# A change to a kernel

A Trainium2 kernel in Tile for eight cores. Each change is traced through the code before it is run; then its result is given, and at the end why.

## The inputs

From the reference program:

~~~python
kernel_name = 'mk_flamingo_gated_d1_seqx_r8_8a1ce5'
~~~

The reference program's inputs, by name, type and shape, before any split over the cores:

~~~text
x: bfloat16 [128, 64, 128]
ctx_1024: bfloat16 [128, 64, 128]
g_xattn: bfloat16 [1]
g_ffn: bfloat16 [1]
L0_xattn_Wq: bfloat16 [128, 128]
L0_xattn_Wk: bfloat16 [128, 128]
L0_xattn_Wv: bfloat16 [128, 128]
L0_xattn_Wp: bfloat16 [128, 128]
L0_xattn_bp: bfloat16 [128]
L0_ffn_gate_kernel: bfloat16 [128, 8]
L0_ffn_w0_kernel: bfloat16 [8, 128, 256]
L0_ffn_w1_kernel: bfloat16 [8, 128, 256]
L0_ffn_wo_kernel: bfloat16 [8, 256, 128]
~~~

## The kernel

This version passes the check below. Parts that the changes do not touch are left out, as marked.

~~~python
import numpy as np
import ml_dtypes
from concourse import mybir
F32 = mybir.dt.float32
BF16 = mybir.dt.bfloat16
AF = mybir.ActivationFunctionType
OP = mybir.AluOpType
AX = mybir.AxisListType
NE = 8
def input_shard_spec():
    eight = ("core_a", "core_b", "hbm")
    return {"x": (eight, None, None), "ctx_1024": (eight, None, None)}
def _consts():
    pos = np.arange(64, dtype=np.float64)
    theta = 1.0 / 10000.0 ** (2.0 * np.arange(64) / 128.0)
    ang = pos[:, None] * theta[None, :]
    c = np.repeat(np.cos(ang), 2, axis=1)
    s = np.repeat(np.sin(ang), 2, axis=1)
    s[:, 0::2] *= -1.0
    feat = np.stack([c.T, s.T], axis=1).reshape(128, 128)
    tok = np.tile(np.stack([c, s], axis=1).reshape(64, 256), (2, 1))
    mask = np.zeros((128, 4, 64))
    for p in range(128):
        mask[p, (p % 32) // 8, :] = 1.0
    mask = np.ascontiguousarray(mask.reshape(128, 256).astype(ml_dtypes.bfloat16)).view(np.float32)
    f32 = np.concatenate([mask, feat, tok], axis=1).astype(np.float32)
    sel = np.zeros((128, 8, 128))
    for n in range(8):
        sel[n, n, :] = 1.0
    eye = np.eye(128)
    cen = (eye - 1.0 / 128.0).astype(ml_dtypes.bfloat16)
    return eye.astype(ml_dtypes.bfloat16), cen, sel.reshape(128, 1024).astype(ml_dtypes.bfloat16), f32
BIAS = (18500, 14700, 3000, 900)
ABIAS = (5900, 1500, 5100, 5800)
PBIAS = (27000, -900, 2700, 24600)
VBIAS = (10400, 2500, 3600, 2800)
WARM = 1.6
FILL = 0.0
RATE = 1.0
OWED = 200
CREDIT = 600
FILL_TO = 8000
KP = (0, 1, 2)
VP = (0, 1, 2, 3)
PB = {(0, 3), (0, 4), (0, 6), (0, 7), (1, 1), (1, 2), (1, 3), (2, 1), (2, 4), (2, 5), (2, 6), (3, 3)}
ENGINES = ("PE", "ACT", "DVE", "POOL", "SP")
LIMIT = {"s": 3, "a": 2, "b": 2, "o": 1, "gl": 4, "prod": 4, "xs": 3, "h1s": 3}
SAB = ("s", "a", "b")
class _Plan:
    def __init__(self):
        self.ops, self.writer, self.readers, self.kind, self.release = [], {}, {}, {}, {}
        self.bias, self.now_bias, self.warm, self.cols = [], 0, WARM, []
    def val(self, name, *kinds):
        self.kind[name] = kinds
    def at(self, name, t):
        self.release[name] = t
    def op(self, engines, fn, r=(), w=(), lat=0, heavy=0, cols=None):
        self.bias.append(self.now_bias)
        k = len(self.ops)
        engines = dict(engines)
        self.cols.append(cols if cols is not None else 1.2 * engines.get("PE", 0))
        if self.warm and "PE" in engines:
            engines["PE"] = int(engines["PE"] / self.warm)
        self.ops.append((engines, fn, tuple(r), tuple(w), lat, heavy))
        for n in r:
            self.readers.setdefault(n, []).append(k)
        for n in w:
            self.writer.setdefault(n, []).append(k)
    @staticmethod
    def gap(a, b):
        if a == b:
            return 0 if a == "PE" else 60
        return 205 if a == "PE" else 155
    def run(self, noise=None):
        n = len(self.ops)
        preds = [set() for _ in range(n)]
# ... lines 77 to 102 left out
        live, frees = set(), []
        wait = [len(p) for p in preds]
        ready = []
        def arrive(k):
            t = max([self.release.get(x, 0) for x in self.ops[k][2]], default=0)
            ready.append((k, t))
# ... lines 109 to 165 left out
        return starts
    def emit(self, starts, filler, until):
        last, owed = 0, 0.0
        for t, k, e in starts:
            if e == "PE" and t < until:
                owed += RATE * (t - last)
                n = max(0, int((t - last) / 66 + FILL) if t > 6000 else int((t - last - 60) / 130))
                n = max(n, int((owed - OWED) / 128)) if t > 6000 else n
                filler(n)
                owed -= 128 * n
            self.ops[k][1](e)
            if e == "PE":
                c = self.ops[k][0][e]
                owed = max(owed + RATE * c - self.cols[k], -CREDIT)
                last = t + c
def kernel(tc, ins, outs):
    nc = tc.nc
    out = outs[0]
    eye_np, cen_np, sel_np, f32_np = _consts()
    c_eye = nc.inline_tensor(eye_np, name="c_eye")
    c_cen = nc.inline_tensor(cen_np, name="c_cen")
    c_sel = nc.inline_tensor(sel_np, name="c_sel")
    c_f32 = nc.inline_tensor(f32_np, name="c_f32")
    NF = f32_np.shape[1]
    xv = ins["x"][:, :, :].flatten_outer_dims().rearrange("(h g p i) e -> h p g (i e)", h=2, g=2, i=2)
    cv = ins["ctx_1024"][:, :, :].flatten_outer_dims().rearrange("(h g p i) e -> h p g (i e)", h=2, g=2, i=2)
    with (
        tc.sbuf_pool(name="const", bufs=1) as cp,
        tc.sbuf_pool(name="act", bufs=1) as ap_,
        tc.sbuf_pool(name="work", bufs=4) as wk,
        tc.psum_pool(name="ps_s", bufs=3) as pss,
        tc.psum_pool(name="ps_a", bufs=2) as psa,
        tc.psum_pool(name="ps_b", bufs=2) as psb,
        tc.psum_pool(name="ps_o", bufs=1) as pso,
    ):
        x_in = [cp.tile([128, 4, 128], BF16, name=f"x_in{h}") for h in range(2)]
        ctx_in = [cp.tile([128, 4, 128], BF16, name=f"ctx_in{h}") for h in range(2)]
        ident = cp.tile([128, 128], BF16, name="ident")
        cen = cp.tile([128, 128], BF16, name="cen")
        sel8 = cp.tile([128, 8, 128], BF16, name="sel8")
        cf = cp.tile([128, NF], F32, name="cf")
        wload = [cp.tile([128, 128], BF16, name=f"wload{i}") for i in range(4)]
        gsc = cp.tile([128, 2], BF16, name="gsc")
        bpl = cp.tile([1, 128], BF16, name="bpl")
        gate = cp.tile([128, 8], BF16, name="gate")
        w0 = cp.tile([128, 8, 256], BF16, name="w0")
        w1 = cp.tile([128, 8, 256], BF16, name="w1")
        wo = cp.tile([128, 8, 2, 128], BF16, name="wo")
        gi = lambda t: t[:].rearrange("p (g i) e -> p g (i e)", i=2)
        nc.sync.dma_start(out=gi(x_in[0]), in_=xv[0])
        nc.scalar.dma_start(out=gi(ctx_in[0]), in_=cv[0])
        nc.sync.dma_start(out=ident[:], in_=c_eye[:, :])
        nc.scalar.dma_start(out=wload[1][:], in_=ins["L0_xattn_Wk"][:, :])
        nc.sync.dma_start(out=wload[0][:], in_=ins["L0_xattn_Wq"][:, :])
        nc.scalar.dma_start(out=cf[:, 0:256], in_=c_f32[:, 0:256])
        nc.sync.dma_start(out=wload[2][:], in_=ins["L0_xattn_Wv"][:, :])
        nc.scalar.preload_act_table_set("exp_and_others")
        nc.sync.dma_start(out=cf[:, 256:512], in_=c_f32[:, 256:512])
        nc.sync.dma_start(out=gi(ctx_in[1]), in_=cv[1])
        nc.sync.dma_start(out=gi(x_in[1]), in_=xv[1])
        nc.sync.dma_start(out=gsc[:, 0:1], in_=ins["g_xattn"][:].unsqueeze(0).to_broadcast([128, 1]))
        nc.sync.dma_start(out=gsc[:, 1:2], in_=ins["g_ffn"][:].unsqueeze(0).to_broadcast([128, 1]))
        nc.sync.dma_start(out=wload[3][:], in_=ins["L0_xattn_Wp"][:, :])
        nc.sync.dma_start(out=gate[:], in_=ins["L0_ffn_gate_kernel"][:, :])
        nc.sync.dma_start(out=cen[:], in_=c_cen[:, :])
        nc.sync.dma_start(out=bpl[:], in_=ins["L0_xattn_bp"][:].unsqueeze(0))
        nc.sync.dma_start(out=sel8[:].rearrange("p n m -> p (n m)"), in_=c_sel[:, :])
        nc.sync.dma_start(out=w0[:], in_=ins["L0_ffn_w0_kernel"][:, :, :].rearrange("n e h -> e n h"))
        nc.sync.dma_start(out=w1[:], in_=ins["L0_ffn_w1_kernel"][:, :, :].rearrange("n e h -> e n h"))
        nc.sync.dma_start(
            out=wo[:].rearrange("p n c e -> p n (c e)"),
            in_=ins["L0_ffn_wo_kernel"][:, :, :].rearrange("n (p c) e -> p n (c e)", c=2))
# ... lines 238 to 240 left out
        ones1 = cp.tile([2, 128], BF16, name="ones1")
        mhalf = cp.tile([128, 4], F32, name="mhalf")
        vflat = [ap_.tile([128, 576], BF16, name=f"vblk{h}") for h in range(4)]
        vblk = [v[:].rearrange("p (a b c d) -> p a b c d", a=2, b=16, c=2) for v in vflat]
        th = cp.tile([128, 2], F32, name="th")
        thh = cp.tile([128, 1], F32, name="thh")
        Q4 = range(4)
        qt = lambda nm, shp, dt: [ap_.tile(shp, dt, name=f"{nm}{q}") for q in Q4]
        xT = qt("xT", [128, 256], BF16)
        xn = qt("xn", [128, 2, 128], BF16)
        xnT = qt("xnT", [128, 2, 128], BF16)
        qT = qt("qT", [128, 256], BF16)
        ctxT = qt("ctxT", [128, 256], BF16)
        kk = qt("kk", [128, 2, 256], BF16)
        vv = qt("vv", [128, 2, 2, 128], BF16)
        vvs = qt("vvs", [128, 2, 2, 128], BF16)
        kks = qt("kks", [128, 2, 256], BF16)
        qexp = qt("qexp", [128, 4, 4, 64], BF16)
        kT = qt("kT", [128, 256], BF16)
        pts = [[ap_.tile([128, 2, 2, 4, 64], BF16, name=f"pt{q}_{g}") for g in range(2)] for q in Q4]
        rec_all = ap_.tile([128, 4, 16, 2], F32, name="rec")
        rec = [rec_all[:, q] for q in Q4]
        okay = [ap_.tile([128, 128], BF16, name=f"okay{i}") for i in range(2)]
        pay = [ap_.tile([128, 256 + 2 * (q == 0)], BF16, name=f"pay{q}") for q in Q4]
        res = [t[:, 0:256].rearrange("p (i e) -> p i e", i=2) for t in pay]
        every = [ap_.tile([128, 8, 256 + 2 * (q == 0)], BF16, name=f"every{q}") for q in Q4]
        again = qt("again", [128, 8, 256], BF16)
        onec = cp.tile([128, 1], BF16, name="onec")
        cnt = ap_.tile([1, 1], F32, name="cnt")
        bad = ap_.tile([1, 1], mybir.dt.int32, name="bad")
        attn = qt("attn", [128, 2, 128], BF16)
        aT = qt("aT", [128, 256], BF16)
        x1 = qt("x1", [128, 2, 128], F32)
        x2 = qt("x2", [128, 2, 128], BF16)
        x2T = qt("x2T", [128, 256], BF16)
        wTr = qt("wTr", [128, 256], BF16)
        wB = qt("wB", [128, 8, 256], BF16)
        st1, st2 = qt("st1", [128, 2, 6], F32), qt("st2", [128, 2, 6], F32)
        mv1, mv2 = qt("mv1", [128, 2, 2], F32), qt("mv2", [128, 2, 2], F32)
        ve1, ve2 = qt("ve1", [128, 2], F32), qt("ve2", [128, 2], F32)
        rs1, rs2 = qt("rs1", [128, 2], F32), qt("rs2", [128, 2], F32)
        top, ss = qt("top", [128, 2, 8], F32), qt("ss", [128, 2, 1], F32)
        uu, sel, tt = qt("uu", [128, 2, 8], F32), qt("sel", [128, 2, 8], F32), qt("tt", [128, 2, 8], F32)
        ww = qt("ww", [128, 2, 128], BF16)
        wd = [nc.dram_tensor(f"wd{q}", [8, 256], BF16) for q in Q4]
        wall = [cp.tile([128, 128], BF16, name=f"wall{i}") for i in range(3)]
        wallv = cp.tile([128, 256], BF16, name="wallv")
        gcc = cp.tile([128, 2, 8], BF16, name="gcc")
        gc_f = cp.tile([128, 8], F32, name="gc_f")
        wpg_f = cp.tile([128, 8], F32, name="wpg_f")
        wpr = cp.tile([128, 136], BF16, name="wpr")
        wpg_lo = cp.tile([128, 8], BF16, name="wpg_lo")
        idg = cp.tile([128, 136], BF16, name="idg")
        bpr = cp.tile([2, 136], BF16, name="bpr")
        bps = cp.tile([1, 128], BF16, name="bps")
        bpc = cp.tile([128, 2], BF16, name="bpc")
        bg = cp.tile([2, 8], F32, name="bg")
        plan = _Plan()
        EN_ = {"DVE": nc.vector, "POOL": nc.gpsimd}
        op, val, at = plan.op, plan.val, plan.at
        T = {}
        pools = {"s": pss, "a": psa, "b": psb, "o": pso}
        def bank(name, shape, dt):
            if name not in T:
                (k,) = plan.kind[name]
                T[name] = pools[k].tile(shape, dt, name=k)
            return T[name]
        def work(name, shape, dt):
            if name not in T:
                T[name] = wk.tile(shape, dt, name=plan.kind[name][0])
            return T[name]
        def copy(e, out, in_):
            if e == "ACT":
                return nc.scalar.copy(out, in_)
            return nc.vector.tensor_copy(out=out, in_=in_)
        def vset(q):
            nc.vector.memset(vflat[q][:].bitcast(F32), 0.0)
            for b in range(2):
                nc.vector.memset(vblk[q][64 * b : 64 * b + 64, :, :, b, 8:9], 1.0)
        sw = lambda a: a.rearrange("p (m t) -> p m t", t=2)
        xt = lambda src, q: [src[q // 2][:, 2 * (q % 2) + i, :] for i in range(2)]
        def transp(name, srcs):
            p = bank(name, [128, 2, 128], BF16)
            for i, s in enumerate(srcs):
                nc.tensor.transpose(p[0 : s.free_size(), i, :], s, ident[:])
        def wtr(i):
            nc.tensor.transpose(bank(f"ptw{i}", [128, 2, 128], BF16)[:, 0, :], wload[i][:], ident[:])
        for nm, t in (("inx01", 11020), ("ident", 11700), ("ctx01", 11600), ("Wk", 12050), ("Wq", 12300), ("cfa", 12800),
                      ("Wv", 13000), ("cfb", 13600), ("ctx23", 14000), ("inx23", 14400), ("g", 14800), ("Wp", 15300),
                      ("gate", 15600), ("cen", 16100), ("bpl", 16300), ("sel8", 16700), ("w0", 18600), ("w1", 20200), ("wo", 21800)):
            at(nm, t - 8700)
        xs_ = {0: "inx01", 1: "inx01", 2: "inx23", 3: "inx23"}
        cs_ = {0: "ctx01", 1: "ctx01", 2: "ctx23", 3: "ctx23"}
        for q in Q4:
            op({"DVE": 350}, lambda e, q=q: vset(q), w=[f"vset{q}"])
        def ev(name, n):
            return {"ACT": int(51 + 0.833 * n), "DVE": int(66 + 0.52 * n)}
        val("ptw0", "s", "a", "b"), val("ptw1", "s", "a", "b"), val("ptw2", "s", "a", "b"), val("ptw3", "s", "a", "b")
        op({"PE": 107}, lambda e: wtr(1), r=["Wk", "ident"], w=["ptw1"])
        def f(e):
            p = T["ptw1"][:, 0, :]
            copy(e, wall[1][:], p)
            for t in range(2):
                copy(e, sw(wall[2][:])[:, :, t], sw(p)[:, :, 1 - t])
        op({"ACT": 370, "DVE": 393}, f, r=["ptw1"], w=["wallk"])
        op({"PE": 107}, lambda e: wtr(0), r=["Wq", "ident"], w=["ptw0"])
        op(ev("", 128), lambda e: copy(e, wall[0][:], T["ptw0"][:, 0, :]), r=["ptw0"], w=["wallq"])
        op({"PE": 107}, lambda e: wtr(2), r=["Wv", "ident"], w=["ptw2"])
        def f(e):
            p = T["ptw2"][:, 0, :]
            copy(e, wallv[:, 0:128], p)
            for t in range(2):
                copy(e, sw(wallv[:, 128:256])[:, :, t], sw(p)[:, :, 1 - t])
        op({"ACT": 370, "DVE": 393}, f, r=["ptw2"], w=["wallv"])
        def f(e):
            nc.scalar.activation(th[:], gsc[:], AF.Tanh)
            nc.scalar.mul(thh[:], th[:, 1:2], 0.5)
        op({"ACT": 300}, f, r=["g"], w=["th"])
        op({"PE": 107}, lambda e: wtr(3), r=["Wp", "ident"], w=["ptw3"])
        def f(e):
            if e == "ACT":
                nc.scalar.mul(wpr[:, 0:128], T["ptw3"][:, 0, :], th[:, 0:1])
            else:
                nc.vector.tensor_scalar(out=wpr[:, 0:128], in0=T["ptw3"][:, 0, :], scalar1=th[:, 0:1], scalar2=None, op0=OP.mult)
        op({"ACT": 251, "DVE": 200}, f, r=["ptw3", "th"], w=["wpr"])
        val("pg", "s"), val("pg2", "s"), val("pb1", "s"), val("pb2", "s")
        op({"PE": 30}, lambda e: nc.tensor.matmul(bank("pg", [128, 8], F32)[:], lhsT=cen[:], rhs=gate[:], start=True, stop=True),
           r=["cen", "gate"], w=["pg"])
        def f(e):
            nc.vector.tensor_copy(out=gc_f[:], in_=T["pg"][:])
            nc.vector.tensor_copy(out=gcc[:, 0, :], in_=gc_f[:])
            nc.vector.tensor_tensor(out=gcc[:, 1, :], in0=gc_f[:], in1=gcc[:, 0, :], op=OP.subtract)
        op({"DVE": 480}, f, r=["pg"], w=["gcc"])
        def f(e):
            p = bank("pg2", [128, 8], F32)
            for r in range(2):
                nc.tensor.matmul(p[:], lhsT=wload[3][:], rhs=gcc[:, r, :], start=(r == 0), stop=(r == 1))
        op({"PE": 60}, f, r=["gcc", "Wp"], w=["pg2"])
        def f(e):
            nc.vector.tensor_scalar(out=wpg_f[:], in0=T["pg2"][:], scalar1=th[:, 0:1], scalar2=None, op0=OP.mult)
            nc.vector.tensor_copy(out=wpr[:, 128:136], in_=wpg_f[:])
            nc.vector.tensor_tensor(out=wpg_lo[:], in0=wpg_f[:], in1=wpr[:, 128:136], op=OP.subtract)
        op({"DVE": 540}, f, r=["pg2", "th"], w=["wpg"])
        def f(e):
            nc.gpsimd.tensor_copy(out=idg[:, 0:128], in_=ident[:])
            nc.gpsimd.tensor_copy(out=idg[:, 128:136], in_=gcc[:, 0, :])
        op({"POOL": 400}, f, r=["gcc", "ident"], w=["idg"])
        op({"DVE": 163}, lambda e: nc.vector.tensor_scalar(out=bps[:], in0=bpl[:], scalar1=th[0:1, 0:1], scalar2=None, op0=OP.mult),
           r=["bpl", "th"], w=["bps"])
        op({"PE": 90}, lambda e: nc.tensor.transpose(bank("pb1", [128, 128], BF16)[:, 0:1], bps[:], ident[0:1, 0:1]),
           r=["bps", "ident"], w=["pb1"])
        def f(e):
            nc.vector.memset(bpc[:], 0.0)
            nc.vector.memset(bpr[:], 0.0)
            nc.vector.memset(ones1[:], 1.0)
            nc.vector.tensor_copy(out=bpr[0:1, 0:128], in_=bps[:])
            nc.vector.tensor_copy(out=bpc[:, 0:1], in_=T["pb1"][:, 0:1])
        op({"DVE": 480}, f, r=["pb1", "bps"], w=["bpc"])
        def f(e):
            p = bank("pb2", [2, 8], F32)
            for r in range(2):
                nc.tensor.matmul(p[:], lhsT=bpc[:], rhs=gcc[:, r, :], start=(r == 0), stop=(r == 1))
        op({"PE": 30}, f, r=["bpc", "gcc"], w=["pb2"])
        def f(e):
            nc.vector.tensor_copy(out=bg[:], in_=T["pb2"][:])
            nc.vector.tensor_copy(out=bpr[0:1, 128:136], in_=bg[0:1, :])
        op({"DVE": 210}, f, r=["pb2"], w=["bpr"])
        def front(q):
            def f(e):
                if q == 0:
                    nc.vector.memset(mhalf[:], -0.5)
                x = xt(x_in, q)
                for j in range(2):
                    nc.vector.bn_stats(out=st1[q][:, j, :], in_=x[j])
                for j in range(2):
                    nc.vector.bn_aggr(out=mv1[q][:, j, :], in_=st1[q][:, j, :])
                nc.vector.tensor_scalar(out=ve1[q][:], in0=mv1[q][:, :, 1], scalar1=1e-5, scalar2=None, op0=OP.add)
            op({"DVE": 720}, f, r=[xs_[q]], w=[f"mv1{q}"])
            op({"POOL": 664}, lambda e: nc.gpsimd.tensor_tensor(out=rs1[q][:], in0=ve1[q][:], in1=mhalf[:, 0:2], op=OP.pow),
               r=[f"mv1{q}"], w=[f"rs1{q}"])
            def f(e):
                x = xt(x_in, q)
                for j in range(2):
                    EN_[e].tensor_scalar(
                        out=xn[q][:, j, :], in0=x[j], scalar1=mv1[q][:, j, 0:1], scalar2=rs1[q][:, j : j + 1],
                        op0=OP.subtract, op1=OP.mult)
# ... lines 427 to 431 left out
            op({"PE": 213}, lambda e: nc.tensor.matmul(
                bank(f"pq{q}", [128, 256], F32)[:], lhsT=wall[0][:], rhs=xnT[q][:].rearrange("e i p -> e p i"), start=True, stop=True),
               r=[f"xnT{q}", "wallq"], w=[f"pq{q}"])
            op({"ACT": 264, "DVE": 335}, lambda e: copy(e, qT[q][:], T[f"pq{q}"][:]), r=[f"pq{q}"], w=[f"qT{q}"])
            op({"DVE": 600}, lambda e: nc.vector.tensor_tensor(
                out=qexp[q][:], in0=qT[q][:].rearrange("p (b q) -> p b q", q=64).unsqueeze(2).to_broadcast([128, 4, 4, 64]),
                in1=msk.unsqueeze(1).to_broadcast([128, 4, 4, 64]), op=OP.mult), r=[f"qT{q}", "cfa"], w=[f"qexp{q}"])
# ... lines 439 to 443 left out
            def f(e):
                p = bank(f"pk{q}", [128, 2, 256], F32)
                for r in range(2):
                    nc.tensor.matmul(p[:, r, :], lhsT=wall[1 + r][:], rhs=ctxT[q][:], start=True, stop=True)
            op({"PE": 426}, f, r=[f"ctxT{q}", "wallk"], w=[f"pk{q}"])
            kv = lambda a: a[:].rearrange("p s (b q) -> p s b q", q=64)
            if q in KP:
                op({"ACT": 478}, lambda e: nc.scalar.copy(kks[q][:], T[f"pk{q}"][:]), r=[f"pk{q}"], w=[f"kks{q}"])
                op({"POOL": 1107}, lambda e: nc.gpsimd.tensor_tensor(
                    out=kv(kk[q]), in0=kv(kks[q]), in1=ctab.unsqueeze(2).to_broadcast([128, 2, 4, 64]), op=OP.mult),
                   r=[f"kks{q}", "cfa"], w=[f"kk{q}"])
            else:
                op({"DVE": 602}, lambda e: nc.vector.tensor_tensor(
                    out=kv(kk[q]), in0=kv(T[f"pk{q}"]), in1=ctab.unsqueeze(2).to_broadcast([128, 2, 4, 64]), op=OP.mult),
                   r=[f"pk{q}", "cfa"], w=[f"kk{q}"])
            op({"DVE": 202, "POOL": 623}, lambda e: (nc.vector if e == "DVE" else nc.gpsimd).tensor_tensor(
                out=kT[q][:], in0=kk[q][:, 0, :], in1=kk[q][:, 1, :], op=OP.add), r=[f"kk{q}"], w=[f"kT{q}"])
            val(f"pv{q}", *SAB)
            plan.now_bias = VBIAS[q]
            def f(e):
                p = bank(f"pv{q}", [128, 2, 256], F32)
                for t in range(2):
                    nc.tensor.matmul(p[:, t, :], lhsT=ctxT[q][:, 128 * t : 128 * t + 128], rhs=wallv[:], start=True, stop=True)
            op({"PE": 426}, f, r=[f"ctxT{q}", "wallv"], w=[f"pv{q}"])
            va = lambda a: a[:].rearrange("p t s f -> p t (s f)")
            if q in VP:
                op({"ACT": 478}, lambda e: nc.scalar.copy(va(vvs[q]), T[f"pv{q}"][:]), r=[f"pv{q}"], w=[f"vvs{q}"])
                op({"POOL": 1107}, lambda e: nc.gpsimd.tensor_tensor(
                    out=va(vv[q]), in0=va(vvs[q]), in1=vtab.unsqueeze(1).to_broadcast([128, 2, 256]), op=OP.mult),
                   r=[f"vvs{q}", "cfb"], w=[f"vv{q}"])
            else:
                op({"DVE": 602}, lambda e: nc.vector.tensor_tensor(
                    out=va(vv[q]), in0=T[f"pv{q}"][:], in1=vtab.unsqueeze(1).to_broadcast([128, 2, 256]), op=OP.mult),
                   r=[f"pv{q}", "cfb"], w=[f"vv{q}"])
            for b in range(2):
                ps = slice(64 * b, 64 * b + 64)
                op({"DVE": 202, "POOL": 623}, lambda e, b=b, ps=ps: (nc.vector if e == "DVE" else nc.gpsimd).tensor_tensor(
                    out=vblk[q][ps, :, :, b, 0:8],
                    in0=vv[q][ps, :, 0, :].rearrange("p t (h d) -> p t h d", d=8),
                    in1=vv[q][ps, :, 1, :].rearrange("p t (h d) -> p t h d", d=8), op=OP.add),
                   r=[f"vv{q}", f"vset{q}"], w=[f"vblk{q}"])
            val(f"pxt{q}", "s")
            op({"PE": 214}, lambda e: transp(f"pxt{q}", xt(x_in, q)), r=[xs_[q], "ident", f"pt{q}0"], w=[f"pxt{q}"])
            op(ev("", 256), lambda e: copy(e, *nat(xT[q], T[f"pxt{q}"])), r=[f"pxt{q}"], w=[f"xT{q}"])
        def attention(q):
            for gp in range(2):
                val(f"sa{q}{gp}", "a"), val(f"sb{q}{gp}", "b")
                def f(e, gp=gp):
                    sc = [bank(f"s{'ab'[g]}{q}{gp}", [128, 2, 4, 64], F32) for g in range(2)]
                    for s in range(2):
                        for b in range(2):
                            for g in range(2):
                                gg, bt = 2 * gp + g, 2 * s + b
                                nc.tensor.matmul(
                                    sc[g][64 * b : 64 * b + 64, s, :, :],
                                    lhsT=kT[q][32 * gg : 32 * gg + 32, 64 * bt : 64 * bt + 64],
                                    rhs=qexp[q][32 * gg : 32 * gg + 32, bt, :, :],
                                    start=True, stop=True, skip_group_check=True)
                op({"PE": 430}, f, cols=512, r=[f"kT{q}", f"qexp{q}"], w=[f"sa{q}{gp}", f"sb{q}{gp}", "scm"])
                for g in range(2):
                    op({"ACT": 478}, lambda e, g=g, gp=gp: nc.scalar.activation(
                        pts[q][gp][:, g], T[f"s{'ab'[g]}{q}{gp}"][:], AF.Exp, scale=float(1.0 / np.sqrt(8.0))),
                       r=[f"s{'ab'[g]}{q}{gp}"], w=[f"pt{q}{gp}"])
            val(f"ov{q}", "s")
            for hh in range(2):
                def f(e, hh=hh):
                    ovt = bank(f"ov{q}", [128, 512], F32)
                    ov = ovt[:, 0:288].rearrange("p (h b d) -> p h b d", h=16, b=2)
                    for hd in range(8 * hh, 8 * hh + 8):
                        for s in range(2):
                            nc.tensor.matmul(
                                ov[64 * s : 64 * s + 64, hd, :, :],
                                lhsT=pts[q][hd // 8][:, (hd // 4) % 2, s, hd % 4, :],
                                rhs=vblk[q][:, s, hd, :, :], start=True, stop=True, skip_group_check=True)
                op({"PE": 850}, f, cols=288, r=[f"pt{q}{hh}", f"vblk{q}"] + ([f"ovx{q}"] if hh else []), w=[f"ov{q}"] + ([] if hh else [f"ovx{q}"]))
            def f(e):
                ov = T[f"ov{q}"][:, 0:288].rearrange("p (h b d) -> p h b d", h=16, b=2)
                nc.vector.reciprocal(out=rec[q], in_=ov[:, :, :, 8])
                nc.vector.tensor_tensor(
                    out=attn[q][:].rearrange("p b (h d) -> p h b d", d=8), in0=ov[:, :, :, 0:8],
                    in1=rec[q].unsqueeze(3).to_broadcast([128, 16, 2, 8]), op=OP.mult)
            op({"DVE": 730}, f, r=[f"ov{q}"], w=[f"attn{q}", f"rec{q}"])
        def guard():
            flat = rec_all[:].rearrange("p q h b -> p (q h b)")
            def f(e):
                nc.vector.tensor_scalar(out=okay[0][:], in0=flat, scalar1=1e-30, scalar2=None, op0=OP.is_ge)
                nc.vector.scalar_tensor_tensor(out=okay[1][:], in0=flat, scalar=1e30, in1=okay[0][:], op0=OP.is_le, op1=OP.mult,
                    accum_out=pay[0][:, 256:257])
            op({"DVE": 470}, f, r=[f"rec{q}" for q in Q4], w=["okay"])
        def true_max_attention(q):
            for gg in range(4):
                for s in range(2):
                    sc = psa.tile([128, 4, 64], F32, name="a")
                    for b in range(2):
                        for hd in range(4):
                            bt = 2 * s + b
                            nc.tensor.matmul(
                                sc[64 * b : 64 * b + 64, hd, :], lhsT=qexp[q][32 * gg : 32 * gg + 32, bt, hd, :],
                                rhs=kT[q][32 * gg : 32 * gg + 32, 64 * bt : 64 * bt + 64],
                                start=True, stop=True, skip_group_check=True)
                    top_ = wk.tile([128, 4], F32, name="rowmax")
                    low = wk.tile([128, 4, 64], F32, name="shifted")
                    pr = wk.tile([128, 4, 64], BF16, name="probs")
                    nc.vector.reduce_max(out=top_[:], in_=sc[:], axis=AX.X)
                    nc.vector.tensor_tensor(out=low[:], in0=sc[:], in1=top_[:].unsqueeze(2).to_broadcast([128, 4, 64]), op=OP.subtract)
                    nc.scalar.activation(pr[:], low[:], AF.Exp, scale=float(1.0 / np.sqrt(8.0)))
                    pb = psb.tile([128, 4, 64], BF16, name="b")
                    for b in range(2):
                        rows = slice(64 * b, 64 * b + 64)
                        for hd in range(4):
                            nc.tensor.transpose(pb[rows, hd, :], pr[rows, hd, :], ident[rows, rows])
                    nc.vector.tensor_copy(out=pts[q][gg // 2][:, gg % 2, s], in_=pb[:])
        def post(q):
            val(f"pat{q}", "s")
            op({"PE": 214}, lambda e: transp(f"pat{q}", [attn[q][:, b, :] for b in range(2)]), r=[f"attn{q}"], w=[f"pat{q}", f"patm{q}"])
            op(ev("", 256), lambda e: copy(
                e, aT[q][:].rearrange("f (s b q) -> f b s q", s=2, b=2),
                T[f"pat{q}"][:].rearrange("f b (s q) -> f b s q", s=2)), r=[f"pat{q}"], w=[f"aT{q}"])
            val(f"pp{q}", "s")
            def f(e):
                pp = bank(f"pp{q}", [128, 2, 136], F32)
                mm = nc.tensor.matmul
                for i in range(2):
                    o, ol, lx = pp[:, i, :], pp[:, i, 128:136], xT[q][:, i::2]
                    mm(o, lhsT=lx, rhs=idg[:], start=(i == 0), stop=False, skip_group_check=True)
                    mm(ol, lhsT=lx, rhs=gcc[:, 1, :], start=False, stop=False, skip_group_check=True)
                    mm(o, lhsT=ones1[:], rhs=bpr[:], start=False, stop=False, skip_group_check=True)
            op({"PE": 500}, f, cols=288, r=[f"xT{q}", "idg", "gcc", "bpr", "bpc", "wpr", "wpg", f"patm{q}"], w=[f"pp{q}", f"ppx{q}"])
            def f(e):
                pp = T[f"pp{q}"]
                mm = nc.tensor.matmul
                for i in range(2):
                    o, ol, la = pp[:, i, :], pp[:, i, 128:136], aT[q][:, i::2]
                    mm(o, lhsT=la, rhs=wpr[:], start=False, stop=False, skip_group_check=True)
                    mm(ol, lhsT=la, rhs=wpg_lo[:], start=False, stop=(i == 1), skip_group_check=True)
            op({"PE": 260}, f, r=[f"ppx{q}", f"aT{q}", "wpr", "wpg"], w=[f"pp{q}"])
            def f(e):
                xo = T[f"pp{q}"][:, :, 0:128]
                for i in range(2):
                    nc.vector.bn_stats(out=st2[q][:, i, :], in_=xo[:, i, :])
                for i in range(2):
                    nc.vector.bn_aggr(out=mv2[q][:, i, :], in_=st2[q][:, i, :])
                nc.vector.tensor_scalar(out=ve2[q][:], in0=mv2[q][:, :, 1], scalar1=1e-5, scalar2=None, op0=OP.add)
            op({"DVE": 740}, f, r=[f"pp{q}"], w=[f"mv2{q}"])
            op({"POOL": 664}, lambda e: nc.gpsimd.tensor_tensor(out=rs2[q][:], in0=ve2[q][:], in1=mhalf[:, 0:2], op=OP.pow),
               r=[f"mv2{q}"], w=[f"rs2{q}"])
            op({"ACT": 264, "DVE": 335}, lambda e: copy(e, x1[q][:], T[f"pp{q}"][:, :, 0:128]), r=[f"pp{q}"], w=[f"x1{q}"])
            def f(e):
                lg = T[f"pp{q}"][:, :, 128:136]
                bc = lambda a: a.to_broadcast([128, 2, 8])
                for i in range(2):
                    nc.vector.max(out=top[q][:, i, :], in_=lg[:, i, :])
                nc.vector.tensor_tensor(out=sel[q][:], in0=lg, in1=bc(top[q][:, :, 1:2]), op=OP.is_ge)
                nc.vector.tensor_tensor(out=ss[q][:], in0=top[q][:, :, 0:1], in1=top[q][:, :, 1:2], op=OP.add)
                nc.vector.scalar_tensor_tensor(out=uu[q][:], in0=bc(ss[q][:]), scalar=-0.5, in1=lg, op0=OP.mult, op1=OP.add)
            op({"DVE": 530}, f, r=[f"pp{q}"], w=[f"uu{q}"])
            def f(e):
                for i in range(2):
                    EN_[e].tensor_scalar(
                        out=x2[q][:, i, :], in0=x1[q][:, i, :], scalar1=mv2[q][:, i, 0:1], scalar2=rs2[q][:, i : i + 1],
                        op0=OP.subtract, op1=OP.mult)
            op({"DVE": 512, "POOL": 1540}, f, r=[f"x1{q}", f"rs2{q}"], w=[f"x2{q}"])
            def f(e):
                for i in range(2):
                    nc.scalar.activation(tt[q][:, i, :], uu[q][:, i, :], AF.Tanh, scale=rs2[q][:, i : i + 1])
            op({"ACT": 386}, f, r=[f"uu{q}", f"rs2{q}"], w=[f"tt{q}"])
            op({"DVE": 85}, lambda e: nc.vector.scalar_tensor_tensor(
                out=ww[q][:, :, 0:8], in0=tt[q][:], scalar=1.0, in1=sel[q][:], op0=OP.add, op1=OP.mult), r=[f"tt{q}"], w=[f"ww{q}"])
# ... lines 612 to 616 left out
            def f(e):
                np_ = 8 if q else 128
                src = T[f"pw{q}"][0:np_].rearrange("e i p -> e (i p)")
                if e == "ACT":
                    nc.scalar.mul(wTr[q][0:np_, :], src, thh[0:np_, :])
                else:
                    nc.vector.tensor_scalar(out=wTr[q][0:np_, :], in0=src, scalar1=thh[0:np_, :], scalar2=None, op0=OP.mult)
# ... lines 624 to 630 left out
        def moe(q):
            val(f"acc{q}", "o")
            for n in range(NE):
# ... lines 634 to 636 left out
                    def f(e, n=n, i=i):
                        xs = work(f"xs{i}", [128, 2, 256], BF16)
                        xb = x2T[q][:].unsqueeze(1).to_broadcast([128, 2, 256])
                        src = T[f"wb{i}"][:] if e == "DVE" else wB[q][:, n : n + 2, :]
                        (nc.vector if e == "DVE" else nc.gpsimd).tensor_tensor(out=xs[:], in0=src, in1=xb, op=OP.mult)
                    if q == 0:
                        val(f"wb{i}", "s")
                        def g(e, n=n, i=i):
                            pb = bank(f"wb{i}", [128, 2, 256], F32)
                            for r in range(2):
                                nc.tensor.matmul(pb[:, r, :], lhsT=sel8[:, n + r, :], rhs=wTr[q][:], start=True, stop=True)
# ... lines 648 to 657 left out
                def f(e, n=n, i=i):
                    a = bank(f"h0{i}", [128, 2, 256], F32)
                    for c in range(2):
                        nc.tensor.matmul(a[:, c, :], lhsT=w0[:, n, c::2], rhs=x2T[q][:], start=True, stop=True)
                op({"PE": 270}, f, r=[f"x2T{q}", "w0", "scm"], w=[f"h0{i}"])
                op({"ACT": 478}, lambda e, i=i: nc.scalar.activation(work(f"gl{i}", [128, 2, 256], BF16)[:], T[f"h0{i}"][:], AF.Silu),
                   r=[f"h0{i}", "silu"], w=[f"gl{i}"])
                def f(e, n=n, i=i, xsn=xsn):
                    b = bank(f"h1{i}", [128, 2, 256], F32)
                    for c in range(2):
                        nc.tensor.matmul(b[:, c, :], lhsT=w1[:, n, c::2], rhs=T[xsn][:, n % 2, :], start=True, stop=True)
                op({"PE": 270}, f, r=[xsn, "w1", "scm"], w=[f"h1{i}"])
                if (q, n) in PB:
                    val(f"h1s{i}", "h1s")
                    op({"ACT": 478}, lambda e, i=i: nc.scalar.copy(work(f"h1s{i}", [128, 2, 256], BF16)[:], T[f"h1{i}"][:]),
                       r=[f"h1{i}"], w=[f"h1s{i}"])
                    op({"POOL": 1107, "DVE": 331}, lambda e, i=i: EN_[e].tensor_tensor(
                        out=work(f"prod{i}", [128, 2, 256], BF16)[:], in0=T[f"h1s{i}"][:], in1=T[f"gl{i}"][:], op=OP.mult),
                       r=[f"h1s{i}", f"gl{i}"], w=[f"prod{i}"])
                else:
                    op({"DVE": 602}, lambda e, i=i: nc.vector.tensor_tensor(
                        out=work(f"prod{i}", [128, 2, 256], BF16)[:], in0=T[f"h1{i}"][:], in1=T[f"gl{i}"][:], op=OP.mult),
                       r=[f"h1{i}", f"gl{i}"], w=[f"prod{i}"])
                def f(e, n=n, i=i):
                    acc = bank(f"acc{q}", [128, 2, 128], F32)
                    prod = T[f"prod{i}"]
                    for c in range(2):
                        for k in range(2):
                            nc.tensor.matmul(
                                acc[:, k, :], lhsT=prod[:, c, 128 * k : 128 * k + 128], rhs=wo[:, n, c, :],
                                start=(n == 0 and c == 0 and k == 0), stop=(n == 7 and c == 1 and k == 1),
                                skip_group_check=True)
                op({"PE": 265}, f, r=[f"prod{i}", "wo"] + ([f"o{q}{n - 1}"] if n else [f"o{q - 1}7"] if q else []), heavy=650, w=[f"acc{q}", f"o{i}"])
            op({"DVE": 335}, lambda e: nc.vector.tensor_tensor(out=res[q], in0=T[f"acc{q}"][:], in1=x1[q][:], op=OP.add),
               r=[f"acc{q}", f"x1{q}"] + ["okay"] * (q == 0), w=[f"res{q}"], lat=2000)
        first, last, pv = [], [], []
        for q in Q4:
            plan.now_bias = BIAS[q]
            front(q)
            plan.now_bias = ABIAS[q]
            attention(q)
            pv.append(len(plan.ops))
        plan.now_bias = 0
        guard()
        op({"ACT": 1283}, lambda e: None, r=[f"pt{q}{g}" for q in Q4 for g in range(2)], w=["silu"])
        for q in Q4:
            plan.now_bias = PBIAS[q]
            first.append(len(plan.ops))
            post(q)
            plan.now_bias, plan.warm = 0, 0
            moe(q)
            last.append(len(plan.ops))
            plan.warm = WARM
        starts = plan.run()
        dum = cp.tile([128, 128], BF16, name="dum")
        idle = pso.tile([128, 128], F32, name="o")
        def filler(n):
            for _ in range(n):
                nc.tensor.matmul(idle[:], lhsT=dum[:], rhs=dum[:], start=True, stop=True, skip_group_check=True)
        EN = mybir.EngineType
        with tc.manual_schedule(engines={EN.PE, EN.Activation, EN.DVE, EN.Pool}):
            nc.vector.memset(dum[:], 1.0)
            nc.gpsimd.memset(onec[:], 1.0)
            nc.gpsimd.memset(pay[0][:, 256:258], 0.0)
            nc.vector.memset(ww[0][:].rearrange("p a b -> p (a b)").bitcast(F32), 0.0)
            plan.emit(starts, filler, next(t for t, k, e in starts if "silu" in plan.ops[k][3]) + FILL_TO)
        ov_ = out[:, :, :].flatten_outer_dims().rearrange("(r q p i) e -> q p r (i e)", r=8, q=4, i=2)
        def gather(dst, src, *also):
            with tc.collective(replica_groups=[list(range(8))], shared_outs=[t[:] for t in dst], sems=4) as cc:
                incs = [cc.remote_dma_broadcast_einops(dst[q][:], src[q], remote_sem=cc.sems[q], repeat="R p f -> S p R f") for q in range(4)]
                for q in range(4):
                    cc.wait_inc(cc.sems[q], incs[q], acquire=[dst[q][:]])
            for q in range(4):
                for k, eng in enumerate((nc.sync, nc.scalar)):
                    eng.dma_start(out=ov_[q][:, 4 * k : 4 * k + 4, :], in_=dst[q][:, 4 * k : 4 * k + 4, 0:256])
        gather(every, [t[:] for t in pay])
        total = pss.tile([1, 8], F32, name="s")
        nc.tensor.matmul(total[:], lhsT=onec[:], rhs=every[0][:, :, 256], start=True, stop=True)
        nc.vector.reduce_sum(out=cnt[:], in_=total[:], axis=AX.X)
        nc.vector.tensor_scalar(out=bad[:], in0=cnt[:], scalar1=131071.5, scalar2=None, op0=OP.is_gt)
        flag = nc.values_load(bad[0:1, 0:1], min_val=0, max_val=1)
        with tc.If(flag > 0):
            T.clear()
            for q in Q4:
                true_max_attention(q)
                for k in [*range(pv[q] - 3, pv[q]), *range(first[q], last[q])]:
                    plan.ops[k][1](next(iter(plan.ops[k][0])))
            gather(again, [t[:, 0:256] for t in pay])
~~~

## The check

Each version is built for the chip and then run in the instruction-level simulator with its race detector on. The run must end, and the outputs must be finite and agree with the reference within bounds. A version can fail by a data race, a semaphore race, a deadlock, NaN or inf, wrong values, a read of memory that it has not written, or a refusal by the build. The simulator fills memory that was never written with NaN and refuses most reads of bytes that still belong to an earlier tile. Tile gives a tile its slot at its first write; tiles of one tag take their slots in the order in which the code first writes them, while other ready work may be reordered; a deadlock over slots is found when the kernel is built.

## Change 1, to the kernel above

~~~diff
--- before.py
+++ after.py
@@ -29,7 +29,8 @@
         sel[n, n, :] = 1.0
     eye = np.eye(128)
     cen = (eye - 1.0 / 128.0).astype(ml_dtypes.bfloat16)
-    return eye.astype(ml_dtypes.bfloat16), cen, sel.reshape(128, 1024).astype(ml_dtypes.bfloat16), f32
+    head = np.kron(np.eye(16), np.ones((8, 8)))
+    return np.concatenate([eye, head], axis=1).astype(ml_dtypes.bfloat16), cen, sel.reshape(128, 1024).astype(ml_dtypes.bfloat16), f32
 BIAS = (18500, 14700, 3000, 900)
 ABIAS = (5900, 1500, 5100, 5800)
 PBIAS = (27000, -900, 2700, 24600)
@@ -200,7 +201,8 @@
     ):
         x_in = [cp.tile([128, 4, 128], BF16, name=f"x_in{h}") for h in range(2)]
         ctx_in = [cp.tile([128, 4, 128], BF16, name=f"ctx_in{h}") for h in range(2)]
-        ident = cp.tile([128, 128], BF16, name="ident")
+        ident_head = cp.tile([128, 256], BF16, name="ident_head")
+        ident, head = ident_head[:, 0:128], ident_head[:, 128:256]
         cen = cp.tile([128, 128], BF16, name="cen")
         sel8 = cp.tile([128, 8, 128], BF16, name="sel8")
         cf = cp.tile([128, NF], F32, name="cf")
@@ -214,7 +216,7 @@
         gi = lambda t: t[:].rearrange("p (g i) e -> p g (i e)", i=2)
         nc.sync.dma_start(out=gi(x_in[0]), in_=xv[0])
         nc.scalar.dma_start(out=gi(ctx_in[0]), in_=cv[0])
-        nc.sync.dma_start(out=ident[:], in_=c_eye[:, :])
+        nc.sync.dma_start(out=ident_head[:], in_=c_eye[:, :])
         nc.scalar.dma_start(out=wload[1][:], in_=ins["L0_xattn_Wk"][:, :])
         nc.sync.dma_start(out=wload[0][:], in_=ins["L0_xattn_Wq"][:, :])
         nc.scalar.dma_start(out=cf[:, 0:256], in_=c_f32[:, 0:256])
@@ -258,9 +260,17 @@
         qexp = qt("qexp", [128, 4, 4, 64], BF16)
         kT = qt("kT", [128, 256], BF16)
         pts = [[ap_.tile([128, 2, 2, 4, 64], BF16, name=f"pt{q}_{g}") for g in range(2)] for q in Q4]
-        rec_all = ap_.tile([128, 4, 16, 2], F32, name="rec")
-        rec = [rec_all[:, q] for q in Q4]
-        okay = [ap_.tile([128, 128], BF16, name=f"okay{i}") for i in range(2)]
+        rec = qt("rec", [128, 16, 2], F32)
+        ksq = qt("ksq", [128, 256], BF16)
+        escale = ap_.tile([128, 4], F32, name="escale")
+        bound = qt("bound", [128, 1], F32)
+        aq = cp.tile([128, 128], BF16, name="aq")
+        aq4 = cp.tile([128, 128], BF16, name="aq4")
+        aqs = cp.tile([128, 1], F32, name="aqs")
+        aqb = cp.tile([128, 1], BF16, name="aqb")
+        qnorm = cp.tile([128, 1], F32, name="qnorm")
+        quart = cp.tile([128, 1], F32, name="quart")
+        hq = cp.tile([128, 16], BF16, name="hq")
         pay = [ap_.tile([128, 256 + 2 * (q == 0)], BF16, name=f"pay{q}") for q in Q4]
         res = [t[:, 0:256].rearrange("p (i e) -> p i e", i=2) for t in pay]
         every = [ap_.tile([128, 8, 256 + 2 * (q == 0)], BF16, name=f"every{q}") for q in Q4]
@@ -322,9 +332,9 @@
         def transp(name, srcs):
             p = bank(name, [128, 2, 128], BF16)
             for i, s in enumerate(srcs):
-                nc.tensor.transpose(p[0 : s.free_size(), i, :], s, ident[:])
+                nc.tensor.transpose(p[0 : s.free_size(), i, :], s, ident)
         def wtr(i):
-            nc.tensor.transpose(bank(f"ptw{i}", [128, 2, 128], BF16)[:, 0, :], wload[i][:], ident[:])
+            nc.tensor.transpose(bank(f"ptw{i}", [128, 2, 128], BF16)[:, 0, :], wload[i][:], ident)
         for nm, t in (("inx01", 11020), ("ident", 11700), ("ctx01", 11600), ("Wk", 12050), ("Wq", 12300), ("cfa", 12800),
                       ("Wv", 13000), ("cfb", 13600), ("ctx23", 14000), ("inx23", 14400), ("g", 14800), ("Wp", 15300),
                       ("gate", 15600), ("cen", 16100), ("bpl", 16300), ("sel8", 16700), ("w0", 18600), ("w1", 20200), ("wo", 21800)):
@@ -382,7 +392,7 @@
             nc.vector.tensor_tensor(out=wpg_lo[:], in0=wpg_f[:], in1=wpr[:, 128:136], op=OP.subtract)
         op({"DVE": 540}, f, r=["pg2", "th"], w=["wpg"])
         def f(e):
-            nc.gpsimd.tensor_copy(out=idg[:, 0:128], in_=ident[:])
+            nc.gpsimd.tensor_copy(out=idg[:, 0:128], in_=ident)
             nc.gpsimd.tensor_copy(out=idg[:, 128:136], in_=gcc[:, 0, :])
         op({"POOL": 400}, f, r=["gcc", "ident"], w=["idg"])
         op({"DVE": 163}, lambda e: nc.vector.tensor_scalar(out=bps[:], in0=bpl[:], scalar1=th[0:1, 0:1], scalar2=None, op0=OP.mult),
@@ -485,6 +495,36 @@
             val(f"pxt{q}", "s")
             op({"PE": 214}, lambda e: transp(f"pxt{q}", xt(x_in, q)), r=[xs_[q], "ident", f"pt{q}0"], w=[f"pxt{q}"])
             op(ev("", 256), lambda e: copy(e, *nat(xT[q], T[f"pxt{q}"])), r=[f"pxt{q}"], w=[f"xT{q}"])
+        def query_bound():
+            val("pa1", *SAB), val("pa2", *SAB), val("pa3", *SAB)
+            op({"PE": 107}, lambda e: nc.tensor.matmul(
+                bank("pa1", [128, 128], F32)[:], lhsT=wall[0][:], rhs=wall[0][:], start=True, stop=True), r=["wallq"], w=["pa1"])
+            op({"DVE": 202}, lambda e: nc.vector.tensor_tensor(out=aq[:], in0=T["pa1"][:], in1=head, op=OP.mult), r=["pa1", "ident"], w=["aq"])
+            op({"PE": 107}, lambda e: nc.tensor.matmul(
+                bank("pa2", [128, 128], F32)[:], lhsT=aq[:], rhs=aq[:], start=True, stop=True), r=["aq"], w=["pa2"])
+            op({"ACT": 250}, lambda e: nc.scalar.activation(aq4[:], T["pa2"][:], AF.Square, accum_out=aqs[:]), r=["pa2"], w=["aqs"])
+            op({"DVE": 62}, lambda e: nc.vector.tensor_copy(out=aqb[:], in_=aqs[:]), r=["aqs"], w=["aqb"])
+            op({"PE": 60}, lambda e: nc.tensor.matmul(
+                bank("pa3", [128, 1], F32)[:], lhsT=head, rhs=aqb[:], start=True, stop=True), r=["aqb"], w=["pa3"])
+            op({"DVE": 70}, lambda e: nc.vector.tensor_copy(out=qnorm[:], in_=T["pa3"][:]), r=["pa3"], w=["qnorm"])
+            op({"POOL": 650}, lambda e: nc.gpsimd.tensor_tensor(out=qnorm[:], in0=qnorm[:], in1=quart[:], op=OP.pow), r=["qnorm"], w=["qnorm4"])
+            op({"DVE": 75}, lambda e: nc.vector.tensor_scalar(
+                out=hq[:], in0=head[:, 0::8], scalar1=qnorm[:], scalar2=128.0, op0=OP.mult, op1=OP.mult), r=["qnorm4"], w=["hq"])
+        def score_bound(q):
+            op({"DVE": 202, "ACT": 330, "POOL": 623}, lambda e: (
+                nc.scalar.activation(ksq[q][:], kT[q][:], AF.Square) if e == "ACT" else
+                EN_[e].tensor_tensor(out=ksq[q][:], in0=kT[q][:], in1=kT[q][:], op=OP.mult)), r=[f"kT{q}"], w=[f"ksq{q}"])
+            val(f"pz{q}", *SAB)
+            def f(e):
+                pz = bank(f"pz{q}", [128, 2, 16], F32)
+                for s in range(2):
+                    nc.tensor.matmul(pz[:, s, :], lhsT=ksq[q][:, 128 * s : 128 * s + 128], rhs=hq[:], start=True, stop=True, skip_group_check=True)
+            op({"PE": 200}, f, r=[f"ksq{q}", "hq"], w=[f"pz{q}"])
+            def f(e):
+                nc.vector.tensor_reduce(out=bound[q][:], in_=T[f"pz{q}"][:], op=OP.max, axis=AX.XY)
+                nc.vector.tensor_scalar(
+                    out=escale[:, q : q + 1], in0=bound[q][:], scalar1=51200.0, scalar2=float(1.0 / np.sqrt(8.0)), op0=OP.is_le, op1=OP.mult)
+            op({"DVE": 225}, f, r=[f"pz{q}"], w=[f"esc{q}"])
         def attention(q):
             for gp in range(2):
                 val(f"sa{q}{gp}", "a"), val(f"sb{q}{gp}", "b")
@@ -501,9 +541,9 @@
                                     start=True, stop=True, skip_group_check=True)
                 op({"PE": 430}, f, cols=512, r=[f"kT{q}", f"qexp{q}"], w=[f"sa{q}{gp}", f"sb{q}{gp}", "scm"])
                 for g in range(2):
-                    op({"ACT": 478}, lambda e, g=g, gp=gp: nc.scalar.activation(
-                        pts[q][gp][:, g], T[f"s{'ab'[g]}{q}{gp}"][:], AF.Exp, scale=float(1.0 / np.sqrt(8.0))),
-                       r=[f"s{'ab'[g]}{q}{gp}"], w=[f"pt{q}{gp}"])
+                    op({"ACT": 520}, lambda e, g=g, gp=gp: nc.scalar.activation(
+                        pts[q][gp][:, g], T[f"s{'ab'[g]}{q}{gp}"][:], AF.Exp, scale=escale[:, q : q + 1]),
+                       r=[f"s{'ab'[g]}{q}{gp}", f"esc{q}"], w=[f"pt{q}{gp}"])
             val(f"ov{q}", "s")
             for hh in range(2):
                 def f(e, hh=hh):
@@ -518,18 +558,14 @@
                 op({"PE": 850}, f, cols=288, r=[f"pt{q}{hh}", f"vblk{q}"] + ([f"ovx{q}"] if hh else []), w=[f"ov{q}"] + ([] if hh else [f"ovx{q}"]))
             def f(e):
                 ov = T[f"ov{q}"][:, 0:288].rearrange("p (h b d) -> p h b d", h=16, b=2)
-                nc.vector.reciprocal(out=rec[q], in_=ov[:, :, :, 8])
+                nc.vector.reciprocal(out=rec[q][:], in_=ov[:, :, :, 8])
                 nc.vector.tensor_tensor(
                     out=attn[q][:].rearrange("p b (h d) -> p h b d", d=8), in0=ov[:, :, :, 0:8],
-                    in1=rec[q].unsqueeze(3).to_broadcast([128, 16, 2, 8]), op=OP.mult)
-            op({"DVE": 730}, f, r=[f"ov{q}"], w=[f"attn{q}", f"rec{q}"])
+                    in1=rec[q][:].unsqueeze(3).to_broadcast([128, 16, 2, 8]), op=OP.mult)
+            op({"DVE": 730}, f, r=[f"ov{q}"], w=[f"attn{q}"])
         def guard():
-            flat = rec_all[:].rearrange("p q h b -> p (q h b)")
-            def f(e):
-                nc.vector.tensor_scalar(out=okay[0][:], in0=flat, scalar1=1e-30, scalar2=None, op0=OP.is_ge)
-                nc.vector.scalar_tensor_tensor(out=okay[1][:], in0=flat, scalar=1e30, in1=okay[0][:], op0=OP.is_le, op1=OP.mult,
-                    accum_out=pay[0][:, 256:257])
-            op({"DVE": 470}, f, r=[f"rec{q}" for q in Q4], w=["okay"])
+            op({"DVE": 70}, lambda e: nc.vector.tensor_reduce(out=pay[0][:, 256:257], in_=escale[:], op=OP.min, axis=AX.X),
+               r=[f"esc{q}" for q in Q4], w=["okay"])
         def true_max_attention(q):
             for gg in range(4):
                 for s in range(2):
@@ -694,6 +730,9 @@
         for q in Q4:
             plan.now_bias = BIAS[q]
             front(q)
+            if q == 0:
+                query_bound()
+            score_bound(q)
             plan.now_bias = ABIAS[q]
             attention(q)
             pv.append(len(plan.ops))
@@ -718,9 +757,10 @@
         with tc.manual_schedule(engines={EN.PE, EN.Activation, EN.DVE, EN.Pool}):
             nc.vector.memset(dum[:], 1.0)
             nc.gpsimd.memset(onec[:], 1.0)
+            nc.gpsimd.memset(quart[:], 0.25)
             nc.gpsimd.memset(pay[0][:, 256:258], 0.0)
             nc.vector.memset(ww[0][:].rearrange("p a b -> p (a b)").bitcast(F32), 0.0)
-            plan.emit(starts, filler, next(t for t, k, e in starts if "silu" in plan.ops[k][3]) + FILL_TO)
+            plan.emit(starts, filler, min(next(t for t, k, e in starts if "silu" in plan.ops[k][3]) + FILL_TO, next(t for t, k, e in starts if "o00" in plan.ops[k][3])))
         ov_ = out[:, :, :].flatten_outer_dims().rearrange("(r q p i) e -> q p r (i e)", r=8, q=4, i=2)
         def gather(dst, src, *also):
             with tc.collective(replica_groups=[list(range(8))], shared_outs=[t[:] for t in dst], sems=4) as cc:
@@ -734,7 +774,7 @@
         total = pss.tile([1, 8], F32, name="s")
         nc.tensor.matmul(total[:], lhsT=onec[:], rhs=every[0][:, :, 256], start=True, stop=True)
         nc.vector.reduce_sum(out=cnt[:], in_=total[:], axis=AX.X)
-        nc.vector.tensor_scalar(out=bad[:], in0=cnt[:], scalar1=131071.5, scalar2=None, op0=OP.is_gt)
+        nc.vector.tensor_scalar(out=bad[:], in0=cnt[:], scalar1=1023.5 * float(np.float32(1.0 / np.sqrt(8.0)).astype(ml_dtypes.bfloat16)), scalar2=None, op0=OP.is_lt)
         flag = nc.values_load(bad[0:1, 0:1], min_val=0, max_val=1)
         with tc.If(flag > 0):
             T.clear()
~~~

### Trace

**Step 1. The hunks.**
- `_consts`: `c_eye` becomes [128, 256], with a 16-block `head` on the right.
- Tiles: `ident_head` with two slices, `ident` and `head`. Its DMA is widened.
- Storage: `rec_all` and `okay` go. `rec`, `ksq`, `escale`, `bound`, `aq`, `aq4`, `aqs`, `aqb`, `qnorm`, `quart` and `hq` arrive.
- `ident[:]` becomes `ident` in `transp`, `wtr` and `idg`.
- New `query_bound` uses banks pa1 to pa3. New `score_bound` uses bank pz{q}. All may be s, a or b.
- Exp takes its scale from `escale[:, q : q + 1]` and reads `esc{q}`.
- `attention` writes a per-q `rec`. `guard` becomes a min over `escale`.
- Call sites, a `quart` memset, and the filler limit become a min with the start of `o00`.
- The flag threshold becomes `is_lt` against 1023.5 times a bf16 constant.

**Step 2. Constant and slices.** `np.concatenate([eye, head], axis=1)` is 128 × 256 and `ident_head` is [128, 256], so `in_=c_eye[:, :]` matches. `ident` is now an access pattern. The printed uses `ident[0:1, 0:1]` and `ident[rows, rows]` slice it again and name the same elements. `head` is written by the same DMA as `ident`. The first reader of `head` is the `aq` op, with "ident" among its reads. Later readers come after it through data.

**Step 3. Does pa1 hold the right matrix?** `wtr(0)` transposes Wq and `wall[0]` takes it. Queries are `wall[0].T @ xnT`, so columns of `wall[0]` are output features. `lhsT=wall[0][:], rhs=wall[0][:]` gives the 128 × 128 Gram matrix of features. Multiplying by `head` keeps 8 × 8 blocks A, one per head. Heads are consecutive groups of 8: the mask uses `(p % 32) // 8` within 32-partition groups. The bound works on the layout that the scores use.

**Step 4. The chain to hq.** `aq` is symmetric, so pa2 = A². Square with `accum_out=aqs` gives the row sum of (A²)ᵢⱼ², which is the diagonal of A⁴. pa3 = `head` × `aqb` adds eight of them, giving tr A⁴ on every partition of that head. The power 0.25 is at least λmax(A), up to rounding. `head[:, 0::8]` takes columns 0, 8, …, 120, so shape [128, 16] agrees with `hq`. Times 128 covers the squared length of a normalised row. Values are positive sums of squares, so the power has no negative base. The exponent `quart` is memset to 0.25 before `plan.emit`, while the first pow comes inside it.

**Step 5. Operand rules there.** `aq` reads PSUM as one input and SBUF as the other, with only one tensor from PSUM, as the Trainium skill's page "PSUM — Partial Sum Buffer" requires. The POOL pow reads `qnorm` and `quart`, both SBUF. It writes `qnorm` in place over the same element, and the DVE copy out of pa3 precedes it by the `qnorm` name and by the tile dependency. Matmul operands are bf16 with fp32 PSUM outputs. `aqs` is fp32, so that accumulation is not narrow. The later cast to `aqb` is a copy.

**Step 6. Does score_bound's partition match exp's partition?** pz[:, s, :] comes from `ksq[q][:, 128 * s : 128 * s + 128]`, so partition p covers key tokens p and 128 + p. In `attention`, partition 64b + j, half s, holds key 64(2s + b) + j = 128s + 64b + j. For s = 0, b = 0, j = 5: partition 5, key 5. For s = 1, b = 1, j = 63: partition 127, key 255. Both agree. The reduce runs over both free dims, [128, 2, 16] to [128, 1]. `escale` column q is written by the next DVE instruction from `bound`; Tile places the same-engine wait on this tile dependency.

**Step 7. The numbers.** √51200 ≈ 226.3, divided by √8 is 80. exp(80) ≈ 5.5e34, and 64 terms give 3.5e36, below the fp32 and bf16 maximum. exp(−80) ≈ 1.8e-35 is a normal number and its reciprocal is finite. Within the bound, reciprocals stay finite. Beyond it, scale 0 makes exp give 1, still finite, and the column is marked 0. Small rounding of `aq` or `ksq` has room: fp32 overflow lies near 88.

**Step 8. The flag.** is_le then mult gives 0 or 0.35355. The min lands in bf16: 0.35355 × 512 = 181.02, so 181/512 = 0.353515625. All good: 8 × 128 × that = 1024v, exactly summable, and 1024v < 1023.5v is false, flag 0. One bad partition: 1023v < 1023.5v, flag 1. The Python constant rounds through the same bf16. Could the bf16 output be refused as low-precision accumulation? A min selects one input and accumulates nothing, and the removed `accum_out` wrote the same bf16 column. The builder's exact test is not printed, so a small doubt stays.

**Step 9. Is the payload written in order?** `nc.gpsimd.memset(pay[0][:, 256:258], 0.0)` precedes the guard's DVE write in code; Tile records the overlap. The broadcast reads the tile afterwards. `escale` is fully written before the min, since guard reads `esc0` to `esc3`.

**Step 10. The fallback.** `range(pv[q] - 3, pv[q])` must be ov 0, ov 1 and the normalising op. `score_bound` stands before `attention`, and attention still ends with those three. The replay does not use `escale`: `true_max_attention` rewrites `pts` with its own exp. `first` and `last` are recorded after guard, as before. With `T.clear()` each bank is made anew.

**Step 11. Slots: does exp waiting on esc{q} close a cycle?** sa and sb may hold a and b while exp waits for esc{q}. That waits for pz{q}, which waits for a bank among s, a and b. For q = 0: two a and two b may be held, and s has three. s holders are mostly transposes and projections that drain by a copy or a multiply; `pxt0` requires `pt00`, so it cannot hold s ahead of exp. pa1, pa2 and pa3 each drain into one reader. For later q, ov and pp may hold s, and whether the plan keeps room is decided by `run`, which is partly left out. The printed names show no forced cycle.

**Step 12. The filler and pso.** `idle` and `acc0` share the one "o" slot. A filler after the first acc0 write would ask for a slot already passed on. `if e == "PE" and t < until` with `until` at most the start of `o00` stops this: at the `o00` op itself t < until is false. `o00` exists as `f"o{i}"`, matching the reader `o{q}{n - 1}`. The line tightens the guard.

**Step 13. Neighbours, tables and space.** Square in `aq4` and possibly in `ksq` runs before the exps that need it, hence before "silu". A set switch, if needed, is placed when the kernel is built; the Trainium skill's page "ScalarE: Activation LUTs" says a load is put before every activation that needs one. The removed `okay` tiles had no other reader. SBUF grows by about 3 KiB a partition while the large tiles sum to well under 208 KiB. The two pz matmuls write disjoint columns, each with start=True and no accumulation across them, so clearing bits harms nothing.

**Step 14. Left-out lines.** Parts of front, moe, post and run are not printed and no verdict is drawn from them.

**Step 15. Forecast.** No fault is established. The riskiest new access is the per-partition `escale` in exp, closed by the key-to-partition match of `ksq[q][:, 128 * s : ...]` and by `esc{q}` in its reads. Remaining doubts are a slot cycle from exp's new dependency and a builder rule on the bf16 min. The expectation is a pass.

Verdict before the run: it passes the check (chance of passing: 84 in 100).

### Result

The version passed the check.

## Why change 1 passed

A near version deadlocked:

~~~text
concourse.bass_interp.DeadlockException: Deadlock detected!
Tile o_1108 (needed by I-1109, InstMatmult from kernel.py::722) is waiting for a slot of tag 'o' (without tag= or offset=, a tile's tag is its name) of pool 'ps_o' (bufs=1); all of that tag's slots are held by o_348.
If the tiles on a line above must be live at the same time, raise bufs= for their tag or give some of them another tag.
Core 0, ins I-1110, InstMatmult from kernel.py::722 deadlocked waiting for instruction I-1109, InstMatmult from kernel.py::722 to start in instruction I-1110
[cut]
~~~

From that version to this one:

~~~diff
--- before.py
+++ after.py
@@ -761,5 +761,5 @@
             nc.gpsimd.memset(pay[0][:, 256:258], 0.0)
             nc.vector.memset(ww[0][:].rearrange("p a b -> p (a b)").bitcast(F32), 0.0)
-            plan.emit(starts, filler, next(t for t, k, e in starts if "silu" in plan.ops[k][3]) + FILL_TO)
+            plan.emit(starts, filler, min(next(t for t, k, e in starts if "silu" in plan.ops[k][3]) + FILL_TO, next(t for t, k, e in starts if "o00" in plan.ops[k][3])))
         ov_ = out[:, :, :].flatten_outer_dims().rearrange("(r q p i) e -> q p r (i e)", r=8, q=4, i=2)
         def gather(dst, src, *also):
~~~

The place where it would break is the single `o` slot (`bufs=1`), shared by `idle` and each `acc{q}`. `emit` calls `filler(n)` before the op it is processing. With `until` at most the start of `o00`, the test `t < until` is already false at `o00` itself and at every later start. So all writes to `idle` precede the first `acc0` matmul on PE, provided `starts` is in time order (the lines of `run` that order it are left out). `idle` can then give up its slot.

The near version had only silu start + `FILL_TO`. The message says `o_1108` waits for tag `o`, held by `o_348`. Counting back from the hunk header that puts `for q in Q4:` at line 730, `kernel.py::722` is the `nc.tensor.matmul(` that writes `acc`, so `o_1108` is an `acc` tile. The differing line changes only where fillers go, and fillers write only `idle`, so `o_348` is `idle` and the waiting tile is the first one after it, `acc0`. A filler placed after `acc0`'s first matmul keeps `idle` unreleased, while that matmul blocks the filler behind it in PE's queue. The two versions differ in this one line, so the `min` removes the cycle.

Rule: a slot stays held until its tile's last access, and inside `tc.manual_schedule` a listed engine, here PE, issues its instructions in the order written. The first half is how Tile frees a slot, since a tile's release depends on all its accessors; the message shows only that the older tile still held it. The second is what the kernel's `tc.manual_schedule`, with `EN.PE` among its engines, fixes. In the earlier passing kernel the same slot was shared under the old limit. Likely its `o00` start fell after the last filler there, but the plan times are not printed.

On a chip. No chip run of this version is shown, and a pass in the simulator leaves that open.

The trace in hindsight. Step 12 decided it: it found the shared `o` slot and the `min` that stops fillers at `o00`. Its mechanism is reversed where it says a late filler "would ask for a slot already passed on". The message has the new tile waiting while the older one still holds the slot. Step 15 names "the per-partition `escale` in exp" as the riskiest access, but the near run shows the riskiest place was the filler limit. Recounts hold: √51200/√8 = 80, 181/512 = 0.353515625, 8 × 128 = 1024. The pass settles step 8's doubt about the bf16 min and step 11's doubt about a slot cycle, which rested on the partly left-out `run`. The fallback in step 10 has no run shown that takes it.

To carry over. When a change moves planned start times or adds ops, check that a filler writing a tile in a `bufs=1` tag makes its last write before the next tile of that tag is first written on the same engine, where `tc.manual_schedule` fixes that engine's order.
